# A change to a kernel

A Trainium2 kernel in raw Bass. Each change is traced through the code before it is run; then its result is given, and at the end why.

## The inputs

The reference program's inputs, by name, type and shape:

~~~text
L0_attn_x: float32 [8, 1024, 256]
L0_attn_phase: float32 [4, 256]
L0_attn_Wq: float32 [256, 1024]
L0_attn_bq: float32 [1024]
L0_attn_Wk: float32 [256, 1024]
L0_attn_bk: float32 [1024]
L0_attn_Wv: float32 [256, 1024]
L0_attn_bv: float32 [1024]
L0_attn_Wo: float32 [1024, 256]
L0_attn_bo: float32 [256]
L0_ffn_router_w: float32 [8, 256]
L0_ffn_router_b: float32 [8]
L0_ffn_temperature: float32 [1]
L0_ffn_wg: float32 [8, 256, 512]
L0_ffn_wp: float32 [8, 256, 512]
L0_ffn_wo: float32 [8, 512, 256]
~~~

## The kernel

This version passes the check below. Parts that the changes do not touch are left out, as marked.

~~~python
from contextlib import ExitStack
import concourse.bass as bass
from concourse import mybir
F32 = mybir.dt.float32
F32R = mybir.dt.float32r
I32 = mybir.dt.int32
ALU = mybir.AluOpType
ACT = mybir.ActivationFunctionType
AX = mybir.AxisListType
NB, S, D, H = 8, 1024, 256, 4
E, F = 8, 512
N = NB * S
NT = N // 128
NQ = NT // 4
NM = 2 * NT + E - 1
NW = NM + NM % 2
ITERS = 3
QE = 4
class Chain:
    def __init__(self, eng, sem):
        self.eng, self.sem, self.n = eng, sem, 0
    def __call__(self, ins):
        self.n += 1
        ins.then_inc(self.sem, 1)
        self.eng.wait_ge(self.sem, self.n)
def program(nc, x, phase, Wq, bq, Wk, bk, Wv, bv, Wo, bo, rw, rb, temp, wg, wp, wo, out):
    ctx = ExitStack()
    def sb(name, shape, dt=F32):
        return ctx.enter_context(nc.sbuf_tensor(name, shape, dt))
    def sem(name):
        return ctx.enter_context(nc.semaphore(name))
    with ctx:
        xf = x.rearrange("b s d -> (b s) d")
        of = out.rearrange("b s d -> (b s) d")
        xn_d = nc.dram_tensor("xn_d", [N, D], F32).ap()
        s_d = nc.dram_tensor("s_d", [N, D], F32).ap()
        u_d = nc.dram_tensor("u_d", [N, H * D], F32).ap()
        y_d = nc.dram_tensor("y_d", [2 * N + NM * 128, D], F32).ap()
        m_d = nc.dram_tensor("m_d", [128, 8192], F32).ap()
        brow_d = nc.dram_tensor("brow_d", [32, 128], F32).ap()
        WM = sb("WM", [128, 24576])
        X = WM[:, 0:NT * D].rearrange("p (n d) -> p n d", d=D)
        M_s = WM[:, 16384:24576].rearrange("p (k n) -> p k n", k=2)
        with nc.sbuf_tensor("OH", [128, 2048 + 16 * NW], F32R) as OH:
            pass
        AUX = sb("AUX", [128, 8192])
        Wv_s = AUX[:, 0:2048].rearrange("p (k n) -> p k n", k=2)
        WvT = AUX[:, 2048:4096].rearrange("p (c n) -> p c n", c=8)
        Wo_s = AUX[:, 4096:6144].rearrange("p (c n) -> p c n", c=8)
        bvT = AUX[:, 6144:6152]
        c4 = AUX[0:4, 6160:7184]
        big = [AUX[:, 512 * i:512 * i + 512] for i in range(12)]
        em = AUX[:, 6144:6144 + NM * 7]
        sm = [AUX[:, 7168 + 64 * i:7168 + 64 * i + 64] for i in range(14)]
        WH = sb("WH", [128, 2, 2048], F32R)
        WL = sb("WL", [128, 2, 2048], F32R)
        BR = sb("BR", [128, D])
        QT = WM[:, 0:16384].rearrange("p (x c n) -> p x c n", x=4, c=2)
        XB = sb("XB", [128, 4, D])
        XH = sb("XH", [128, 2, 512], F32R)
# ... lines 61 to 73 stand in the diff
        HS = AUX[:, 1536:2560].rearrange("p (a f) -> p a f", a=2)
        HT = AB[:, :, :].rearrange("p a (c n) -> p a c n", c=4)
        YS = AUX[:, 2560:3072].rearrange("p (a d) -> p a d", a=2)
        toks = AUX[:, 3072:3072 + NM].bitcast(I32)
        gidx = AUX[:, 3072 + NM:3072 + 2 * NM].bitcast(I32)
        rank1h = OH[:, 0:2048].rearrange("p (j r) -> p j r", r=128)
        tile1h = OH[:, 2048:2048 + 16 * NW].rearrange("p (j m) -> p j m", m=NW)
        seli = AUX[:, 6144:8192].rearrange("p (h i n) -> p h i n", h=H, i=4)
        dum_i = AUX[:, 4224:4224 + NM].bitcast(I32)
        dum = AUX[:, 4360:4360 + NM]
        cY1, cY2, cN, cX, cS = (AUX[:, 3072 + 1024 * i:4096 + 1024 * i].rearrange("p (i d) -> p i d", d=D)
# ... lines 85 to 87 left out
        upper = AUX[:, 8064:8192]
        bo_b = sb("bo_b", [128, D])
# ... lines 90 to 95 left out
        bqk = sb("bqk", [128, 2, 8])
        bcs = sb("bcs", [128, 2, 2, 8])
        rstd = sb("rstd", [128, NT])
        slot_m, slot_p, mark, gate = (big[11][:, 128 * i:128 * i + 128].rearrange("p (k n) -> p k n", k=2)
                                      for i in range(4))
        Wst = ((US[:, 0, :, :].rearrange("p c d -> p (c d)"), US[:, 1, :, :].rearrange("p c d -> p (c d)")),
               (XB[:, :, :].rearrange("p i d -> p (i d)"), XTJ[:, :, :, :].rearrange("p k j r -> p (k j r)")))
        eoff = sb("eoff", [128, NW], I32)
        iom_i = eoff
# ... lines 105 to 114 stand in the diff
        tmp_b = sb("tmp_b", [128, 2])
        eps = sb("eps", [128, 1])
# ... lines 117 to 123 stand in the diff
        st = UN[:, 1, 128:128 + 6 * NT].rearrange("p (n s) -> p n s", s=6)
        RT = AB
        RS = TM[:, :].rearrange("p (a n) -> p a n", a=2)
        ps = [ctx.enter_context(nc.psum_tensor(f"ps{i}", [128, 512], F32)) for i in range(8)]
        RING = ps[0:3]
        pXT, pS, pD = ps[3], ps[4:6], ps[7]
        def pM(n):
            return ps[6][:, 256 * (n % 2):256 * (n % 2) + 256] if n < 4 * QE else ps[6 + n % 2][:, 0:256]
        bT, bH, bP, bG = ps[4:8]
        mG, mP, mX, mH, mY = ps[0:2], ps[2:4], ps[4], ps[5], ps[6:8]
        s_wv, s_wo, s_qk, s_ph, s_sm = (sem(n) for n in ("s_wv", "s_wo", "s_qk", "s_ph", "s_sm"))
        s_x = [sem(f"s_x{i}") for i in range(NQ)]
        s_const = sem("s_const")
        s_io = sem("s_io")
        s_pc = sem("s_pc")
        s_vc, s_ac = sem("s_vc"), sem("s_ac")
        s_sinv, s_sina, s_trig = sem("s_sinv"), sem("s_sina"), sem("s_trig")
        s_c4d, s_b3, s_ub = (sem(n) for n in ("s_c4d", "s_b3", "s_ub"))
        s_wvt, s_wvtc, s_m, s_mc = sem("s_wvt"), sem("s_wvtc"), sem("s_m"), sem("s_mc")
        s_var, s_sd, s_xn = sem("s_var"), sem("s_sd"), sem("s_xn")
        s_rm, s_re = sem("s_rm"), sem("s_re")
        s_rt, s_rtc, s_r = sem("s_rt"), sem("s_rtc"), sem("s_r")
        s_sv, s_sa, s_sp = sem("s_sv"), sem("s_sa"), sem("s_sp")
        s_disp, s_eoff = sem("s_disp"), sem("s_eoff")
        s_dum, s_oa, s_ob, s_od, s_sel, s_gp = (sem(n) for n in ("s_dum", "s_oa", "s_ob", "s_od", "s_sel", "s_gp"))
        s_wgl, s_wol = sem("s_wgl"), sem("s_wol")
        s_xb, s_xt, s_xtc, s_xtd = sem("s_xb"), sem("s_xt"), sem("s_xtc"), sem("s_xtd")
        s_ch, s_ca, s_cd = sem("s_ch"), sem("s_ca"), sem("s_cd")
# ... lines 152 to 158 stand in the diff
            sem(n) for n in ("s_gt", "s_gtc", "s_u", "s_gr", "s_h", "s_ht", "s_htc", "s_dn", "s_ye"))
        s_y = [sem("s_y0"), sem("s_y1")]
        s_cl, s_cs, s_ct, s_cg, s_co = (sem(n) for n in ("s_cl", "s_cs", "s_ct", "s_cg", "s_co"))
        s_wsp, s_md, s_xtj, s_gi = (sem(n) for n in ("s_wsp", "s_md", "s_xtj", "s_gi"))
        s_ml = [sem(f"s_ml{j}") for j in range(4)]
# ... lines 164 to 180 stand in the diff
            v = ap[S * (q // 2):S * (q // 2) + S, :].rearrange("(h z i r) d -> z h r i d", h=H, z=2, i=4)
            return v[q % 2]
        def halves(q):
            h = 2 * (q % 2)
            v = xn_d[S * (q // 2):S * (q // 2) + S, :].rearrange("(z p h) d -> p h z d", z=2, h=H)
            return v[:, h:h + 2, :, :]
        u_out = u_d.rearrange("(q r j) n -> q j r n", r=128, j=4)
        u_in = u_d.rearrange("t (g d) -> (t g) d", g=H).rearrange("(x c p) d -> x p c d", c=4, p=128)
        @block.sync
        def _(e):
            e.dma_start(Wv_s, Wv.rearrange("(k p) n -> p k n", p=128)).then_inc(s_wv, 16)
            e.dma_start(Wo_s, Wo.rearrange("(c p) n -> p c n", p=128)).then_inc(s_wo, 16)
            for q in range(NQ):
                e.dma_start(X[:, 4 * q:4 * q + 4, :], blk(xf, q)).then_inc(s_x[q], 16)
# ... lines 195 to 201 left out
            for q in range(NQ):
# ... lines 203 to 211 left out
            for q in range(NQ):
# ... lines 213 to 217 left out
                e.dma_start(BR[16 * k:16 * k + 16, :], brow_d.rearrange("(x a) n -> x (a n)", a=2)).then_inc(s_b3, 16)
            e.dma_start(m_d, WM[:, 16384:24576]).then_inc(s_md, 16)
            def write_u(q, c):
                w = 8 * q + c
                j = c // 2
                e.wait_ge(s_ca, 24 * q + 16 + c + 1)
                e.dma_start(u_out[q, j, :, 512 * (c % 2):512 * (c % 2) + 512], UN[:, w % 3, :]).then_inc(s_uw[w % 3], 16)
            def load_u(n):
# ... lines 226 to 259 stand in the diff
                            e.dma_start(WM[:, 1024 * x:1024 * x + 1024].rearrange("p (k f) -> p k f", f=F),
                                        wg[x].rearrange("(k p) f -> p k f", p=128)).then_inc(s_wgl, 16)
                        for x in range(E):
                            e.dma_start(WM[:, 8192 + 1024 * x:9216 + 1024 * x].rearrange("p (c d) -> p c d", d=D),
                                        wo[x].rearrange("(c p) d -> p c d", p=128)).then_inc(s_wol, 16)
            def segment(q0, q1):
# ... lines 266 to 300 stand in the diff
            for j in range(4):
                cols = slice(1024 * j, 1024 * j + 1024)
                e.dma_start(M_s[:, :, cols], m_d.rearrange("p (k n) -> p k n", k=2)[:, :, cols]).then_inc(s_ml[j], 16)
# ... lines 304 to 312 stand in the diff
        def _(e):
            ch = Chain(e, s_pc)
            ch(e.memset(ident[:, :], 0.0))
            e.affine_select(out=ident[:, :], in_=ident[:, :], compare_op=ALU.not_equal, fill=1.0,
                            base=0, pattern=[[-1, 128]], channel_multiplier=1).then_inc(s_const, 1)
            ch(e.memset(ones[:, :], 1.0))
            e.affine_select(out=upper, in_=ones[:, :], compare_op=ALU.is_gt, fill=0.0,
                            base=0, pattern=[[1, 128]], channel_multiplier=-1).then_inc(s_const, 1)
            e.memset(eps[:, :], 1e-5).then_inc(s_const, 1)
            e.iota(iom_i[:, :], [[1, NW]], base=0, channel_multiplier=0)
            e.iota(ioe_i[:, :], [[-1, E]], base=E, channel_multiplier=0)
            e.iota(ior_i[:, :], [[1, 128]], base=0, channel_multiplier=0)
            ch(e.memset(eh[:, :, :], 0.0))
            e.affine_select(out=eh[:, :, :], in_=eh[:, :, :], compare_op=ALU.not_equal, fill=1.0,
                            base=0, pattern=[[-1, H], [1, H]], channel_multiplier=0)
# ... lines 328 to 330 left out
            for k in range(2):
                ins = e.iota(mark[:, k, :].bitcast(I32).rearrange("p (b h z) -> p b h z", b=NB, h=H),
                             [[8, NB], [1, H], [4, 2]], base=(64 << 7) + (k << 6),
                             channel_multiplier=1 << 7)
            e.drain().then_inc(s_io, 1)
            def xtj(q):
                e.wait_ge(s_xtd, 2 * q + 2)
                if q:
                    e.wait_ge(s_ch, 24 * q)
                for k in range(2):
                    e.tensor_tensor(XTJ[:, k, :, :],
                                    XH[:, k, :].bitcast(F32).rearrange("p (r j) -> p j r", j=4),
                                    XL[:, k, :].bitcast(F32).rearrange("p (r j) -> p j r", j=4),
                                    ALU.add).then_inc(s_xtj, 1)
            def marks(n):
                for k in range(2):
# ... lines 347 to 351 left out
                    e.tensor_scalar(rank1h[:, j % 16, :], ior_f, slot_p[:, k, n:n + 1], mark[:, k, n:n + 1],
                                    ALU.is_equal, ALU.mult).then_inc(s_oa, 1)
            xtj(0)
            xtj(1)
# ... lines 356 to 358 left out
            xtj(2)
            ch(e.iota(dum_i, [[1, NM]], base=2 * N + 256, channel_multiplier=NM))
# ... lines 361 to 363 left out
            xtj(3)
# ... lines 365 to 367 left out
            for q in range(NQ):
                e.wait_ge(s_x[q], 48)
            for m in range(NM + 5):
                if m < NM:
                    if m >= 2:
                        e.wait_ge(s_gt, m - 1)
                    e.indirect_dma_start(XG[:, m % 2, :], None, xn_d,
                                         bass.IndirectOffsetOnAxis(gidx[:, m:m + 1], 0)).then_inc(s_g[m % 2], 16)
                if m >= 5:
                    e.wait_ge(s_ye, m - 4)
                    e.indirect_dma_start(y_d, bass.IndirectOffsetOnAxis(toks[:, m - 5:m - 4], 0),
# ... lines 379 to 408 stand in the diff
            with nc.allow_non_contiguous_dma(reason="small transposed vectors"):
                e.dma_start(pht[:, :], phase.rearrange("h (c p) -> p (h c)", p=128)).then_inc(s_ph, 16)
                e.dma_start(bqk[:, 0, :], bq.rearrange("(c p) -> p c", p=128)).then_inc(s_ph, 16)
                e.dma_start(bqk[:, 1, :], bk.rearrange("(c p) -> p c", p=128)).then_inc(s_ph, 16)
                e.dma_start(bvT, bv.rearrange("(c p) -> p c", p=128)).then_inc(s_sm, 16)
                e.dma_start(bo_b[:, :], bo.partition_broadcast(128)).then_inc(s_sm, 16)
                for k in range(2):
                    e.dma_start(rwT[:, k, :], rw[:, 128 * k:128 * k + 128].rearrange("e p -> p e")).then_inc(s_sm, 16)
# ... lines 417 to 425 left out
            for i in range(16):
# ... lines 427 to 431 left out
                e.activation(M_s[:, k, :].rearrange("p (j g o) -> p j g o", j=4, g=4)[:, 2 * jp:2 * jp + 2, g, :],
# ... lines 433 to 448 left out
                else:
                    e.wait_ge(s_sv, 6 * it + (1, 2, 5)[k])
                e.activation(o, i, f).then_inc(s_sa, 1)
            def sink_end():
                e.wait_ge(s_sv, 6 * ITERS + 1)
                e.activation(ex, sc, ACT.Exp).then_inc(s_sa, 1)
            for it in range(ITERS):
                for k in range(4):
# ... lines 457 to 464 stand in the diff
                    e.wait_ge(s_ch, 24 * q - 8)
                    e.wait_ge(s_xtj, 2 * q)
                e.activation(XH[:, k, :], pXT[:, :], ACT.Copy).then_inc(s_xtc, 1)
            def segment(q0, q1):
                if q0 == 0:
                    xt(0, 0)
                    xt(0, 1)
                for q in range(q0, q1):
                    for c in range(24):
                        e.wait_ge(s_ch, 24 * q + c + 1)
                        b = RING[(24 * q + c) % 3][:, :]
                        if c < 16:
                            x, i = c // 8, c % 8
                            e.activation(QT[:, 2 * x, i % 2, :].rearrange("p (t h) -> p t h", h=H)[:, :, i // 2], b,
                                         ACT.Identity, bias=bcs[:, x, 0, i:i + 1],
                                         scale=trig[:, 0, i:i + 1]).then_inc(s_ca, 1)
                        else:
# ... lines 482 to 484 left out
                            e.activation(UN[:, w % 3, :], b, ACT.Copy).then_inc(s_ca, 1)
                        if 24 * q + c in side:
                            side[24 * q + c]()
                        if (q, c) in silus:
                            silu(silus[q, c])
                        if q + 1 < q1 and c in (17, 20):
                            xt(q + 1, c // 20)
                    for i in range(4):
                        n = 4 * q + i
                        e.wait_ge(s_sub, n + 1)
                        e.activation(SE[:, n % 2, :], SS[:, n % 2, :], ACT.Exp, scale=1.0 / 16).then_inc(s_exp, 1)
                        if i == 1 and (q, 24) in silus:
                            silu(silus[q, 24])
                if q1 == NQ:
                    silu(NQ - 1)
# ... lines 500 to 534 left out
            segment(QE, NQ)
        @block.tensor
        def _(e):
# ... lines 538 to 575 left out
            def rmm(i):
# ... lines 577 to 579 left out
                for k in range(2):
                    mm = e.matmul(ps[i % 3][0:E, 0:256], rwT[:, k, :], RT[:, i % 2, 256 * k:256 * k + 256],
                                  start=(k == 0), stop=(k == 1))
                mm.then_inc(s_rm, 1)
            def rtr(i):
                e.wait_ge(s_re, i + 1)
                for n in range(2):
                    o = 8 * (2 * i + n)
                    mm = e.transpose(bG[:, o:o + 8], RS[0:E, i % 2, 128 * n:128 * n + 128], ident[0:E, 0:E])
# ... lines 589 to 599 left out
            def sink(it, k):
# ... lines 601 to 603 left out
                elif k == 1:
# ... lines 605 to 637 left out
                        for h in range(2):
                            mm = e.matmul(pS[n % 2][:, 128 * c:128 * c + 128], QT[:, x, h, col:col + 128],
                                          QT[:, 2 + x, h, col:col + 128], start=(x == h == 0), stop=(x == h == 1))
                mm.then_inc(s_s, 1)
            def mix(n):
                e.wait_ge(s_atc, n + 1)
                e.wait_ge(s_ub, n + 1)
                if n >= 1:
# ... lines 646 to 652 stand in the diff
                    e.wait_ge(s_oa, 3 * (j // 4) + min(j % 4, 2) + 1)
                    e.wait_ge(s_ob, 2 * (j // 4) + (2 if j % 4 == 3 else 1))
                    e.matmul(pD[:, 0:NW], rank1h[:, j % 16, :], tile1h[:, j % 16, :],
                             start=(j == 0), stop=(j == 2 * NT - 1)).then_inc(s_od, 1)
            def weigh():
                e.wait_ge(s_sel, 1)
                gv = gate.rearrange("p k (b h z) -> p k b h z", b=NB, h=H)
                for i in range(4):
                    for h in range(H):
# ... lines 662 to 664 left out
            def segment(q0, q1):
                if q0 == 0:
                    xt(0, 0)
                    xt(0, 1)
                for q in range(q0, q1):
                    e.wait_ge(s_xtc, 2 * q + 2)
                    e.wait_ge(s_xtd, 2 * q + 2)
                    for c in range(24):
                        b = ring(24 * q + c)
                        if c < 16:
                            for k in range(2):
                                for w, xx in ((WH, XH), (WH, XL), (WL, XH)):
                                    mm = e.matmul(b[:, :], w[:, k, 128 * c:128 * c + 128], xx[:, k, :],
                                                  start=(k == 0 and w is WH and xx is XH), stop=(k == 1 and w is WL))
                        else:
# ... lines 680 to 683 left out
                            a = c - 16
                            if q == QE and a % 2 == 0:
                                e.wait_ge(s_ml[a // 2], 16)
                            for k in range(2):
                                mm = e.matmul(b[:, :], XTJ[:, k, a // 2, :], M_s[:, k, 512 * a:512 * a + 512],
                                              start=(k == 0), stop=(k == 1))
                        mm.then_inc(s_ch, 1)
                        if 24 * q + c in side:
# ... lines 692 to 699 stand in the diff
                    e.wait_ge(s_cd, 16 * q + 16)
                    if q == 1:
                        e.wait_ge(s_disp, 1)
                    for i in range(4):
                        n = 4 * q + i
                        scores(n)
                        if q == 1:
                            mix(n - 4)
                if q1 == QE:
                    weigh()
                for i in range(4):
                    mix(4 * q1 - 4 + i)
# ... lines 712 to 741 left out
            def down(m):
                if m == 0:
                    e.wait_ge(s_wol, 16 * E)
# ... lines 745 to 751 left out
            e.wait_ge(s_wgl, 32 * E)
            e.wait_ge(s_eoff, 1)
            e.wait_ge(s_gi, 1)
            e.wait_ge(s_pm, 4 * QE)
# ... lines 756 to 769 left out
            segment(QE, NQ)
        @block.vector
        def _(e):
# ... lines 773 to 778 left out
            ch(e.tensor_scalar(t0, pht[:, :], 0.15915494309189535, None, ALU.mult))
            ch(e.tensor_scalar(t0, t0, MAGIC, None, ALU.add))
            ch(e.tensor_scalar(t0, t0, -MAGIC, None, ALU.add))
            ch(e.scalar_tensor_tensor(r, t0, -TWO_PI_HI, pht[:, :], ALU.mult, ALU.add))
            ch(e.scalar_tensor_tensor(r, t0, -TWO_PI_LO, r, ALU.mult, ALU.add))
            ch(e.tensor_scalar(r, r, -PI, PI, ALU.max, ALU.min))
            ch(e.scalar_tensor_tensor(t2, r, -1.0, r, ALU.mult, ALU.max))
            e.tensor_scalar(t2, t2, -1.0, 1.5707963267948966, ALU.mult, ALU.add).then_inc(s_sinv, 1)
            e.wait_ge(s_sina, 1)
            for a in range(2):
                for b in range(2):
                    ins = e.tensor_tensor(bcs[:, a, b, :], bqk[:, a, :], trig[:, b, :], ALU.mult)
            ins.then_inc(s_trig, 1)
            e.wait_ge(s_const, 1)
            e.tensor_reduce(maskt[:, :], ident[:, :].rearrange("p (t h) -> p t h", h=H), AX.X, ALU.add)
            ch(e.tensor_reduce(maskr[:, :], ident[:, :].rearrange("p (r a) -> p r a", a=16), AX.X, ALU.add))
            ch(e.tensor_reduce(mask8[:, :], maskt[:, :].rearrange("p (a t) -> p t a", t=8), AX.X, ALU.add))
            for q in range(NQ):
# ... lines 797 to 802 left out
            ch(e.tensor_scalar(mean[:, :], mean[:, :], 0.5, None, ALU.mult))
            ch(e.scalar_tensor_tensor(rstd[:, :], rstd[:, :], 0.25, rstd[:, :], ALU.mult, ALU.mult))
            ch(e.tensor_tensor(tA[:, :], st[:, :, 2], st[:, :, 5], ALU.add))
            e.wait_ge(s_const, 3)
            e.scalar_tensor_tensor(tA[:, :], tA[:, :], 1.0 / D, rstd[:, :], ALU.mult, ALU.add).then_inc(s_var, 1)
            e.wait_ge(s_sd, 1)
            ch(e.reciprocal(rstd[:, :], tA[:, :]))
            def routed(i):
# ... lines 811 to 813 left out
                e.tensor_copy(RS[0:E, i % 2, :], ps[i % 3][0:E, 0:256]).then_inc(s_re, 1)
            for n in range(NT):
                e.tensor_scalar(X[:, n, :], X[:, n, :], mean[:, n:n + 1], rstd[:, n:n + 1],
                                ALU.subtract, ALU.mult).then_inc(s_xn, 1)
# ... lines 818 to 829 left out
            m64, s64, l64, cm, cmx, dg, cs = sm[0:7]
            def ne(a):
                return a.rearrange("p (n e) -> p n e", e=E)
            def bie(a):
                return a.rearrange("p (b i e) -> p b i e", b=NB, i=8)
            def over_e(a):
                return a[:, :, None].broadcast_to([128, NT, E])
            def over_n(a):
                return a[:, None, :].broadcast_to([128, NT, E])
            def over_i(a):
                return a.rearrange("p (b e) -> p b e", e=E)[:, :, None, :].broadcast_to([128, NB, 8, E])
            side = {}
            e.wait_ge(s_sm, 16 * 6)
            e.wait_ge(s_c4d, 16 * 4)
# ... lines 844 to 850 stand in the diff
            ch(e.tensor_scalar(tmp_b[:, 0:1], tmp_b[:, 0:1], 0.1, None, ALU.max))
            e.wait_ge(s_r, NT // 2)
            ch(e.tensor_tensor(ne(sc), ne(bG[:, :]), over_n(rb_b[:, :]), ALU.add))
            ch(e.reciprocal(tmp_b[:, 1:2], tmp_b[:, 0:1]))
            ch(e.tensor_scalar(sc, sc, tmp_b[:, 1:2], None, ALU.mult))
            def sink(it, k):
                if k == 0:
                    ch(e.tensor_reduce(m64, ne(sc), AX.X, ALU.max))
                    e.tensor_tensor(ne(t), ne(sc), over_e(m64), ALU.subtract).then_inc(s_sv, 1)
                elif k == 1:
                    e.wait_ge(s_sa, 4 * it + 1)
                    e.tensor_reduce(s64, ne(ex), AX.X, ALU.add).then_inc(s_sv, 1)
                elif k == 2:
# ... lines 864 to 867 left out
                elif k == 3:
                    e.wait_ge(s_sp, 3 * it + 1)
                    ch(e.tensor_reduce(cmx[0:64, 0:1], bP[0:64, 0:128], AX.X, ALU.max))
                    e.tensor_scalar(dg[0:64, :], ident[0:64, 0:64], cmx[0:64, 0:1], None, ALU.mult).then_inc(s_sv, 1)
                elif k == 4:
                    e.wait_ge(s_sp, 3 * it + 2)
                    e.tensor_tensor(bie(t), bie(sc), over_i(bP[:, 256:320]), ALU.subtract).then_inc(s_sv, 1)
                elif k == 5:
                    e.wait_ge(s_sa, 4 * it + 3)
                    e.tensor_reduce(cs, ex.rearrange("p (b i e) -> p b e i", b=NB, i=8), AX.X,
# ... lines 878 to 891 left out
            def top(g, v, f, oh):
                ch(e.tensor_reduce(v, ne(g), AX.X, ALU.max))
                ch(e.tensor_tensor(ne(t), ne(g), over_e(v), ALU.is_equal))
                ch(e.tensor_tensor(ne(t), ne(t), over_n(ioe[:, :]), ALU.mult))
                ch(e.tensor_reduce(f, ne(t), AX.X, ALU.max))
                ch(e.tensor_tensor(ne(oh), over_n(ioe[:, :]), over_e(f), ALU.is_equal))
            def gates():
# ... lines 899 to 902 left out
                ch(e.tensor_tensor(ne(ex), ne(ex), over_e(m64), ALU.mult))
            def top1():
                top(ex, v1, f1, oh1)
                ch(e.scalar_tensor_tensor(sc, oh1, -4.0, ex, ALU.mult, ALU.add))
            def top2():
# ... lines 908 to 912 left out
                e.tensor_tensor(gate[:, 0, :], v1, rec, ALU.mult)
                e.tensor_tensor(gate[:, 1, :], v2, rec, ALU.mult)
            def place():
                e.wait_ge(s_sp, 3 * ITERS + 1)
                ch(e.tensor_copy(tT.rearrange("p (e n) -> p e n", e=E), bP[:, :].rearrange("p (n e) -> p e n", e=E)))
                ch(e.tensor_tensor_scan(cum, one, tT, 0.0, ALU.mult, ALU.add))
                ch(e.tensor_tensor(t, cum, tT, ALU.subtract))
                c8 = cum.rearrange("p (e n) -> p e n", e=E)[:, :, NT - 1]
                e8 = t.rearrange("p (e n) -> p e n", e=E)[:, :, 0]
# ... lines 922 to 926 left out
                ch(e.tensor_tensor_scan(tend, one[:, 0:8], ntf, 0.0, ALU.mult, ALU.add))
                ch(e.tensor_tensor(tst, tend, ntf, ALU.subtract))
                ch(e.scalar_tensor_tensor(off, tst, 128.0, e8, ALU.mult, ALU.subtract))
                ch(e.tensor_tensor(ne(pos), ne(bG[:, :]), t.rearrange("p (e n) -> p n e", e=E), ALU.add))
                ch(e.tensor_tensor(ne(pos), ne(pos), over_n(off), ALU.add))
                e.wait_ge(s_io, 2)
                ch(e.tensor_scalar(mark.bitcast(I32), mark.bitcast(I32), 16, None, ALU.logical_shift_left))
                for k, oh in enumerate((oh1, oh2)):
                    p = sm[13].bitcast(I32)
                    ch(e.tensor_tensor(t, oh, pos, ALU.mult))
                    ch(e.tensor_reduce(m64, ne(t), AX.X, ALU.add))
                    ch(e.tensor_copy(p, m64))
                    lo, hi = tT[:, 0:64].bitcast(I32), tT[:, 64:128].bitcast(I32)
# ... lines 940 to 950 left out
                e.tensor_scalar(eoff[:, 0:NM], iom[:, :], 1024.0, None, ALU.mult).then_inc(s_eoff, 1)
# ... lines 952 to 959 left out
            def g4(a, n):
                return a[:, n % 2, :].rearrange("p (c g) -> p c g", g=H)
            diag = maskt[:, None, :, None].broadcast_to([128, 4, 32, H])
            def soft_a(n):
                e.wait_ge(s_s, n + 1)
                e.tensor_tensor(TM[:, :].rearrange("p (c t g) -> p c t g", c=4, g=H),
                                pS[n % 2][:, :].rearrange("p (c t g) -> p c t g", c=4, g=H), diag,
                                ALU.mult).then_inc(s_sm1, 1)
                e.wait_ge(s_sm1, n + 1)
                ch(e.tensor_reduce(g4(SS, n), TM[:, :].rearrange("p (c t g) -> p c g t", c=4, g=H), AX.X, ALU.add))
                ch(e.tensor_reduce(sx[:, 0, :], g4(SS, n), AX.X, ALU.max))
                e.tensor_tensor(g4(SS, n), g4(SS, n), sx[:, 0, :, None].broadcast_to([128, 4, 4]),
                                ALU.subtract).then_inc(s_sub, 1)
            def soft_b(n):
# ... lines 974 to 985 stand in the diff
                ch(e.tensor_reduce(AH[:, :].rearrange("p (c h) -> p c h", h=H),
                                   AC[:, 1, :].rearrange("p (c t h) -> p c h t", c=4, h=H), AX.X, ALU.add))
                if n >= 2:
                    e.wait_ge(s_mx, n - 1)
                e.tensor_tensor(AT[:, n % 2, :].rearrange("p (c r h) -> p c r h", c=4, h=H),
                                AH[:, :].rearrange("p (c h) -> p c h", h=H)[:, :, None, :]
                                .broadcast_to([128, 4, 8, H]),
# ... lines 993 to 1011 stand in the diff
                e.wait_ge(s_disp, 1)
                for g in range(NT // 2):
                    if 4 * g // 3 == u:
                        if g >= 4:
                            e.wait_ge(s_od, 4 * g - 12)
                        e.tensor_tensor(tile1h[:, 4 * (g % 4):4 * (g % 4) + 4, :].rearrange("p (n k) m -> p n k m", k=2),
                                        iom_f[:, None, None, :].broadcast_to([128, 2, 2, NW]),
                                        slot_m[:, :, 2 * g:2 * g + 2].rearrange("p k n -> p n k")[:, :, :, None]
                                        .broadcast_to([128, 2, 2, NW]), ALU.is_equal).then_inc(s_ob, 1)
                        e.tensor_scalar(rank1h[:, (4 * g + 3) % 16, :], ior_f, slot_p[:, 1, 2 * g + 1:2 * g + 2],
                                        mark[:, 1, 2 * g + 1:2 * g + 2], ALU.is_equal, ALU.mult).then_inc(s_ob, 1)
            def listed():
# ... lines 1024 to 1026 left out
                wi, hi, lo = (AUX[:, 2048 + NW * i:2048 + NW * i + NM].bitcast(I32) for i in range(3))
                e.tensor_scalar(none, pD[:, 0:NM], 0.0, None, ALU.is_equal)
                ch(e.tensor_scalar(wi, pD[:, 0:NM].bitcast(I32), 16, None, ALU.arith_shift_right))
                e.tensor_tensor(none, none, dum, ALU.mult)
# ... lines 1031 to 1036 left out
                ch(e.tensor_copy(toks, ids))
                e.tensor_scalar(gidx, toks, N - 1, None, ALU.bitwise_and).then_inc(s_gi, 1)
                for h in range(H):
                    ins = e.tensor_tensor(seli[:, h, :, :].rearrange("p i (r a) -> p (i r) a", a=H),
                                          ident[:, :, None].broadcast_to([128, 128, H]),
                                          eh[:, h, None, :].broadcast_to([128, 128, H]), ALU.mult)
                ins.then_inc(s_sel, 1)
            def segment(q0, q1):
                xt(q0, 0)
# ... lines 1046 to 1053 stand in the diff
                            e.tensor_scalar(QT[:, 2 * x + 1, i % 2, :].rearrange("p (t h) -> p t h", h=H)[:, :, i // 2],
                                            RING[(24 * q + c) % 3][:, :], bqk[:, x, i:i + 1], trig[:, 1, i:i + 1],
                                            ALU.add, ALU.mult).then_inc(s_cd, 1)
# ... lines 1057 to 1066 stand in the diff
                            early(silus[q, c - 1])
                        if q + 1 < q1 and c in (17, 20):
                            xt(q + 1, c // 20)
                    if q == QE - 1:
                        listed()
                    if q == 1:
                        spread(0)
                        spread(1)
                        biased(0)
                        biased(1)
                    for i in range(4):
                        n = 4 * q + i
# ... lines 1079 to 1085 stand in the diff
                            if i < 2:
                                spread(i + 2)
                                biased(i + 2)
                    soft_b(4 * q + 3)
                n = 4 * q1 - 4
                spread(n)
                biased(n)
                spread(n + 1)
                biased(n + 1)
                for i in range(4):
                    mixed(n + i)
                    if i < 2:
                        spread(n + i + 2)
                        biased(n + i + 2)
# ... lines 1100 to 1102 left out
            for m in range(NM):
# ... lines 1104 to 1106 left out
                e.tensor_tensor(HS[:, m % 2, :], GR[:, :], mP[m % 2][:, :], ALU.mult).then_inc(s_h, 1)
            segment(QE, NQ)
# ... lines 1109 to 1111 left out
def kernel(**inputs):
# ... lines 1113 to 1122 left out
    o = nc.dram_tensor("out_0_dram", (NB, S, D), _mybir.dt.float32, kind="ExternalOutput").ap()
    program(nc, *args, o)
    r = _run(nc, [arrays], core_ids=[0])
    return r.results[0]["out_0_dram"]
~~~

## The check

Each version is built for the chip and then run in the instruction-level simulator with its race detector on. The run must end, and the outputs must be finite and agree with the reference within bounds. A version can fail by a data race, a semaphore race, a deadlock, NaN or inf, wrong values, a read of memory that it has not written, or a refusal by the build. The simulator fills memory that was never written with NaN and refuses most reads of bytes that still belong to an earlier tile.

## Change 1, to the kernel above

~~~diff
--- before.py
+++ after.py
@@ -61,13 +61,14 @@
         XL = sb("XL", [128, 2, 512], F32R)
         XTJ = sb("XTJ", [128, 2, 4, 128])
         UN = sb("UN", [128, 3, 512])
-        US = sb("US", [128, 2, 4, D])
+        US = sb("US", [128, 3, 4, D])
         TM = sb("TM", [128, 512])
         AB = sb("AB", [128, 2, 512])
         AT = sb("AT", [128, 2, 128])
         AC = sb("AC", [128, 2, 128])
         AH = sb("AH", [128, 16])
-        RO = sb("RO", [128, 2, D])
+        RO = AUX[:, 4496:5008].rearrange("p (a d) -> p a d", a=2)
+        RO8 = AUX[:, 0:2048].rearrange("p (a d) -> p a d", d=D)
         XG = AUX[:, 0:512].rearrange("p (a d) -> p a d", a=2)
         XGT = AUX[:, 512:1024].rearrange("p (a k n) -> p a k n", a=2, k=2)
         GR = AUX[:, 1024:1536]
@@ -105,10 +106,10 @@
         iom = big[10][:, 0:NM]
         iom_f = big[10][:, 136:136 + NW]
         ior_f = big[10][:, 272:400]
-        ior_i = sb("ior_i", [128, 128], I32)
+        ior_i = UN[:, 0, 0:128].bitcast(I32)
         eh = sb("eh", [128, H, H])
         GP = sb("GP", [128, 4, 2, NQ])
-        ioe_i = sb("ioe_i", [128, E], I32)
+        ioe_i = UN[:, 0, 128:136].bitcast(I32)
         ioe = sb("ioe", [128, E])
         rwT = sb("rwT", [128, 2, E])
         rb_b = sb("rb_b", [128, E])
@@ -117,7 +118,7 @@
         i8 = sb("i8", [128, 2, E], I32)
         SS = sb("SS", [128, 2, 16])
         SE = sb("SE", [128, 2, 16])
-        SA = sb("SA", [128, 8, 16])
+        SA = sb("SA", [128, 4, 16])
         sx = sb("sx", [128, 3, 4])
         mean = UN[:, 1, 0:NT]
         tA = UN[:, 1, 64:64 + NT]
@@ -152,7 +153,7 @@
         s_s, s_sm1, s_sub, s_exp, s_atc, s_mx, s_ro = (
             sem(n) for n in ("s_s", "s_sm1", "s_sub", "s_exp", "s_atc", "s_mx", "s_ro"))
         s_uw = [sem(f"s_uw{i}") for i in range(3)]
-        s_us = [sem("s_us0"), sem("s_us1")]
+        s_us = [sem(f"s_us{i}") for i in range(3)]
         s_rs = [sem("s_rs0"), sem("s_rs1")]
         s_g = [sem("s_g0"), sem("s_g1")]
         s_gt, s_gtc, s_u, s_gr, s_h, s_ht, s_htc, s_dn, s_ye = (
@@ -164,17 +165,17 @@
         s_o = sem("s_o")
         s_sa2, s_pm = sem("s_sa2"), sem("s_pm")
         block = ctx.enter_context(nc.Block())
-        items = [0, 1, QE]
-        for k in range(2, QE):
-            items += [k, QE - 1 + k]
-        items += range(2 * QE - 1, NQ)
-        order = {q: k for k, q in enumerate(items)}
-        loads = {q: sum(8 if p < QE else 7 for p in items[:k + 1]) for k, q in enumerate(items)}
-        silus = {(QE, 17): 0, (QE, 24): 1}
-        for k in range(2, QE):
-            silus[QE - 1 + k, 24] = k
-        for q in range(QE, NQ - 1):
-            silus[q + 1, 8 if q < 2 * QE - 1 else 2] = q
+        loads = {q: sum(8 if p < QE else 7 for p in range(q + 1)) for q in range(NQ)}
+        silus = {(4, 13): 0, (4, 24): 1, (5, 4): 2, (5, 18): 3, (6, 2): 4, (6, 24): 5}
+        for q in range(6, NQ - 1):
+            silus[q + 1, 18] = q
+        def ro(n):
+            return RO[:, n % 2, :] if n < 4 * QE else RO8[:, (n - 4 * QE) % 8, :]
+        def cs(q):
+            if q < NQ - 1:
+                return cY1, cY2, cN, cX
+            return [M_s[:, i // 2, 2048 * (i % 2):2048 * (i % 2) + 1024].rearrange("p (i d) -> p i d", d=D)
+                    for i in range(4)]
         def blk(ap, q):
             return ap[512 * q:512 * q + 512, :].rearrange("(i p) d -> p i d", p=128)
         def rows(ap, q):
@@ -226,34 +227,36 @@
                 w = 8 * (n // 4) + 8
                 for i in range(3):
                     e.wait_ge(s_uw[i], 16 * ((w - i + 2) // 3))
-                if n >= 2:
-                    e.wait_ge(s_mx, n - 1)
-                e.dma_start(US[:, n % 2, :, :], u_in[n]).then_inc(s_us[n % 2], 16)
+                if n >= 3:
+                    e.wait_ge(s_mx, n - 2)
+                e.dma_start(US[:, n % 3, :, :], u_in[n]).then_inc(s_us[n % 3], 16)
             def store_r(n):
-                e.wait_ge(s_pm, n + 1)
-                e.dma_start(s_d[128 * n:128 * n + 128, :], RO[:, n % 2, :]).then_inc(s_rs[n % 2], 16)
+                if n < 4 * QE:
+                    e.wait_ge(s_pm, n + 1)
+                    e.dma_start(s_d[128 * n:128 * n + 128, :], ro(n)).then_inc(s_rs[n % 2], 16)
             def store_c(q):
                 if q < QE:
                     e.wait_ge(s_co, q + 1)
                 else:
                     e.wait_ge(s_ro, 4 * (q - QE) + 4)
                 for h in range(H):
-                    e.dma_start(rows(of, q)[h], cX[h:128:4]).then_inc(s_o, 16)
+                    e.dma_start(rows(of, q)[h], cs(q)[3][h:128:4]).then_inc(s_o, 16)
             def load_c(q):
-                yield e.dma_start(cY1, blk(y_d, q)).then_inc(s_cl, 16)
-                yield e.dma_start(cY2, blk(y_d[N:2 * N, :], q)).then_inc(s_cl, 16)
-                yield e.dma_start(cN, blk(xn_d, q)).then_inc(s_cl, 16)
+                y1, y2, xn, xx = cs(q)
+                e.dma_start(y1, blk(y_d, q)).then_inc(s_cl, 16)
+                e.dma_start(y2, blk(y_d[N:2 * N, :], q)).then_inc(s_cl, 16)
+                e.dma_start(xn, blk(xn_d, q)).then_inc(s_cl, 16)
                 if q < QE:
-                    yield e.dma_start(cS, blk(s_d, q)).then_inc(s_cl, 16)
-                e.wait_ge(s_o, 64 * order[q])
+                    e.dma_start(cS, blk(s_d, q)).then_inc(s_cl, 16)
+                if q < NQ - 1:
+                    e.wait_ge(s_o, 64 * q)
                 for h in range(H):
-                    yield e.dma_start(cX[h:128:4], rows(xf, q)[h]).then_inc(s_cl, 16)
+                    e.dma_start(xx[h:128:4], rows(xf, q)[h]).then_inc(s_cl, 16)
             def results(q, q1):
                 for n in range(4 * q - 4, 4 * q):
-                    if n % 4 < 2:
-                        load_u(n + 2)
-                    if n < 4 * QE:
-                        store_r(n)
+                    if n % 4 == 0:
+                        load_u(n + 3)
+                    store_r(n)
                     if q == QE == q1 and n % 4 == 1:
                         e.wait_ge(s_s, 4 * QE)
                         for x in range(E):
@@ -266,35 +269,36 @@
                 for q in range(q0, q1):
                     if q + 1 < NQ:
                         load_xb(q + 1)
-                    if q > q0 and q != 1:
-                        results(q, q1)
-                    ld = iter(())
-                    if QE < q:
-                        store_c(q - 1)
-                        ld = load_c(q - QE + 1 if q < 2 * QE - 1 else q)
+                    if q >= QE:
+                        k = 2 * (q - QE) if q < QE + 2 else q - 2
+                        store_c(k)
+                        load_c(k + 1)
                     for c in range(8):
                         write_u(q, c)
-                        if q == QE and c == 2:
-                            store_c(0)
-                            ld = load_c(1)
-                        for _ in range(2):
-                            next(ld, None)
-                    for _ in ld:
-                        pass
+                        if q > q0 and q != 1:
+                            if c == 1:
+                                load_u(4 * q - 1)
+                            elif c in (3, 5, 7):
+                                store_r(4 * q - 4 + (c - 3) // 2)
                     if q == 1:
                         results(q, q1)
-                    load_u(4 * q)
-                    load_u(4 * q + 1)
-                    if QE <= q < 2 * QE - 1:
-                        store_c(q - QE + 1)
-                        for _ in load_c(q):
-                            pass
+                    for i in range(3):
+                        load_u(4 * q + i)
+                    if q > q0 and q != 1:
+                        store_r(4 * q - 1)
+                    if q in (QE, QE + 1):
+                        k = 2 * (q - QE) + 1
+                        store_c(k)
+                        load_c(k + 1)
                 if q1 == QE:
                     e.wait_ge(s_md, 16)
                     for x in range(E):
                         e.dma_start(WM[:, 16384 + 1024 * x:17408 + 1024 * x].rearrange("p (k f) -> p k f", f=F),
                                     wp[x].rearrange("(k p) f -> p k f", p=128)).then_inc(s_wgl, 16)
-                results(q1, q1)
+                if q1 == QE:
+                    results(q1, q1)
+                else:
+                    load_u(4 * q1 - 1)
             segment(0, QE)
             e.wait_ge(s_u, NM)
             e.wait_ge(s_y[(NM - 3) % 2], 16 * ((NM - 3) // 2 + 1))
@@ -304,9 +308,11 @@
             for i in range(2):
                 e.wait_ge(s_rs[i], 16 * 2 * QE)
                 e.wait_ge(s_y[i], 16 * ((NM - i + 1) // 2))
-            for _ in load_c(0):
-                pass
+            load_c(0)
             segment(QE, NQ)
+            e.wait_ge(s_ch, 24 * NQ)
+            load_c(NQ - 1)
+            store_c(NQ - 2)
             store_c(NQ - 1)
             e.wait_ge(s_o, 64 * NQ)
         @block.gpsimd
@@ -379,30 +385,38 @@
                                          YS[:, (m - 5) % 2, :], None).then_inc(s_y[(m - 5) % 2], 16)
             def total(q):
                 e.wait_ge(s_cl, 16 * loads[q])
-                for k, y in enumerate((cY1, cY2)):
+                y1, y2, xn, _ = cs(q)
+                for k, y in enumerate((y1, y2)):
                     ch(e.tensor_tensor(y, y, GP[:, :, k, q, None].broadcast_to([128, 4, D]), ALU.mult))
-                ch(e.tensor_tensor(cY1, cY1, cY2, ALU.add))
-                e.tensor_tensor(cY1, cY1, cN, ALU.add).then_inc(s_ct, 1)
+                ch(e.tensor_tensor(y1, y1, y2, ALU.add))
+                e.tensor_tensor(y1, y1, xn, ALU.add).then_inc(s_ct, 1)
             def result(n):
-                r, i = RO[:, n % 2, :], n % 4
+                r, i = ro(n), n % 4
+                _, y2, _, xx = cs(n // 4)
                 e.wait_ge(s_pm, n + 1)
-                e.wait_ge(s_cg, order[n // 4] + 1)
-                ch(e.tensor_tensor(r, r, cY2[:, i, :], ALU.mult))
-                e.tensor_tensor(cX[:, i, :], r, cX[:, i, :], ALU.add).then_inc(s_ro, 1)
+                e.wait_ge(s_cg, n // 4 + 1)
+                ch(e.tensor_tensor(r, r, y2[:, i, :], ALU.mult))
+                e.tensor_tensor(xx[:, i, :], r, xx[:, i, :], ALU.add).then_inc(s_ro, 1)
+            def finish(q):
+                for n in range(4 * q, 4 * q + 4):
+                    result(n)
             e.wait_ge(s_gp, 2)
-            for q in range(QE, NQ + 1):
-                if q > QE:
-                    total(q - 1)
+            xtj(4)
+            total(0)
+            total(1)
+            total(2)
+            xtj(5)
+            total(3)
+            total(4)
+            xtj(6)
+            finish(4)
+            total(5)
+            finish(5)
+            for q in range(7, NQ + 1):
                 if q < NQ:
                     xtj(q)
-                if q > QE:
-                    for n in range(4 * q - 4, 4 * q):
-                        result(n)
-                if q == QE:
-                    total(0)
-                    total(1)
-                elif q < 2 * QE - 1:
-                    total(q - QE + 1)
+                total(q - 1)
+                finish(q - 1)
         @block.scalar
         def _(e):
             ch = Chain(e, s_ac)
@@ -457,8 +471,9 @@
                     side[13 * it + (1, 3, 9, 12)[k]] = lambda it=it, k=k: sink(it, k)
             side[13 * ITERS + 1] = sink_end
             def silu(q):
-                e.wait_ge(s_ct, order[q] + 1)
-                e.activation(cY2, cY1, ACT.Silu).then_inc(s_cg, 1)
+                e.wait_ge(s_ct, q + 1)
+                y1, y2, _, _ = cs(q)
+                e.activation(y2, y1, ACT.Silu).then_inc(s_cg, 1)
             def xt(q, k):
                 e.wait_ge(s_xt, 2 * q + k + 1)
                 if q:
@@ -646,7 +661,7 @@
                     e.wait_ge(s_pm, n if n <= 4 * QE else n - 1)
                 for c in range(4):
                     mm = e.matmul(pM(n)[32 * c:32 * c + 32, :],
-                                  AT[:, n % 2, 32 * c:32 * c + 32], US[:, n % 2, c, :], start=True, stop=True)
+                                  AT[:, n % 2, 32 * c:32 * c + 32], US[:, n % 3, c, :], start=True, stop=True)
                 mm.then_inc(s_mx, 1)
             def place(u):
                 for j in range(3 * u, min(3 * u + 3, 2 * NT)):
@@ -692,8 +707,8 @@
                             side[24 * q + c]()
                         if 2 <= q < QE and 24 * q + c >= 51:
                             place(24 * q + c - 51)
-                        if q > q0 and q != 1 and c in (4, 7, 10, 13):
-                            mix(4 * q - 5 + c // 3)
+                        if q > q0 and q != 1 and c in (16, 19, 21, 23):
+                            mix(4 * q - 4 + (16, 19, 21, 23).index(c))
                         if q + 1 < q1 and c in (17, 20):
                             xt(q + 1, c // 20)
                     e.wait_ge(s_ca, 24 * q + 16)
@@ -844,7 +859,7 @@
             e.wait_ge(s_mc, 18)
             e.wait_ge(s_io, 1)
             ch(e.tensor_copy(iom[:, :], iom_i[:, 0:NM]))
-            ch(e.tensor_copy(ioe[:, :], ioe_i[:, :]))
+            ch(e.tensor_copy(ioe[:, :], ioe_i))
             ch(e.tensor_copy(iom_f, iom_i[:, :]))
             ch(e.tensor_copy(ior_f, ior_i[:, :]))
             ch(e.memset(one, 1.0))
@@ -974,12 +989,12 @@
                 e.wait_ge(s_exp, n + 1)
                 ch(e.tensor_reduce(sx[:, 1, :], g4(SE, n), AX.X, ALU.add))
                 ch(e.reciprocal(sx[:, 2, :], sx[:, 1, :]))
-                e.tensor_tensor(SA[:, n % 8, :].rearrange("p (c g) -> p c g", g=H), g4(SE, n),
+                e.tensor_tensor(SA[:, n % 4, :].rearrange("p (c g) -> p c g", g=H), g4(SE, n),
                                 sx[:, 2, :, None].broadcast_to([128, 4, 4]), ALU.mult).then_inc(s_sa2, 1)
             def spread(n):
                 e.wait_ge(s_sa2, n + 1)
                 ch(e.tensor_tensor(AC[:, 0, :].rearrange("p (c t g) -> p c t g", c=4, g=H),
-                                   SA[:, n % 8, :].rearrange("p (c g) -> p c g", g=H)[:, :, None, :]
+                                   SA[:, n % 4, :].rearrange("p (c g) -> p c g", g=H)[:, :, None, :]
                                    .broadcast_to([128, 4, 8, H]),
                                    mask8[:, None, :, None].broadcast_to([128, 4, 8, H]), ALU.mult))
                 ch(e.transpose(AC[:, 1, :], AC[:, 0, :]))
@@ -993,19 +1008,18 @@
                                 maskr[:, None, :, None].broadcast_to([128, 4, 8, H]),
                                 ALU.mult).then_inc(s_atc, 1)
             def biased(n):
-                e.wait_ge(s_us[n % 2], 16 * (n // 2 + 1))
-                u = US[:, n % 2, :, :]
+                e.wait_ge(s_us[n % 3], 16 * (n // 3 + 1))
+                u = US[:, n % 3, :, :]
                 e.tensor_tensor(u, u, BR[:, None, :].broadcast_to([128, 4, D]), ALU.add).then_inc(s_ub, 1)
             def mixed(n):
                 e.wait_ge(s_mx, n + 1)
-                if n >= 2:
-                    e.wait_ge(s_rs[n % 2], 16 * min(n // 2, 2 * QE))
-                if n >= 4 * QE + 2:
-                    e.wait_ge(s_ro, n - 4 * QE - 1)
-                e.tensor_tensor(RO[:, n % 2, :], pM(n), bo_b[:, :],
-                                ALU.add).then_inc(s_pm, 1)
+                if 2 <= n < 4 * QE:
+                    e.wait_ge(s_rs[n % 2], 16 * (n // 2))
+                if n >= 4 * QE + 8:
+                    e.wait_ge(s_ro, n - 4 * QE - 7)
+                e.tensor_tensor(ro(n), pM(n), bo_b[:, :], ALU.add).then_inc(s_pm, 1)
             def early(k):
-                e.wait_ge(s_cg, order[k] + 1)
+                e.wait_ge(s_cg, k + 1)
                 ch(e.tensor_tensor(cS, cS, cY2, ALU.mult))
                 e.tensor_tensor(cX, cS, cX, ALU.add).then_inc(s_co, 1)
             def marks(u):
@@ -1046,8 +1060,6 @@
                 xt(q0, 1)
                 for q in range(q0, q1):
                     for c in range(24):
-                        if q > q0 and q != 1 and c in (0, 3, 6, 9):
-                            spread(4 * q - 4 + c // 3)
                         if c < 16:
                             e.wait_ge(s_ca, 24 * q + c + 1)
                             x, i = c // 8, c % 8
@@ -1057,10 +1069,13 @@
                         if 24 * q + c in side:
                             side[24 * q + c]()
                         if q > q0 and q != 1:
-                            if c in (1, 4, 7, 10):
-                                biased(4 * q - 4 + c // 3)
-                            if c in (5, 8, 11, 14):
-                                mixed(4 * q - 5 + c // 3)
+                            n = 4 * q - 4
+                            if c in (17, 20, 22, 23):
+                                mixed(n + (17, 20, 22, 23).index(c))
+                            if c in (3, 16, 18, 21):
+                                spread(n + (3, 16, 18, 21).index(c))
+                            if c in (11, 16, 18, 21):
+                                biased(n + (11, 16, 18, 21).index(c))
                         if 2 <= q < QE and 24 * q + c >= 48:
                             marks(24 * q + c - 48)
                         if silus.get((q, c - 1), QE) < QE:
@@ -1079,7 +1094,7 @@
                         soft_a(n)
                         if i:
                             soft_b(n - 1)
-                        if i == 2 and (q, 24) in silus:
+                        if i == 2 and silus.get((q, 24), QE) < QE:
                             early(silus[q, 24])
                         if q == 1:
                             mixed(i)
~~~

### Trace

1. Hunks in order.
 - `US` grows to 3 slots. `RO` moves to AUX 4496:5008, and `RO8` is new at AUX 0:2048.
 - `ior_i` and `ioe_i` move into UN slot 0.
 - `SA` shrinks from 8 to 4 slots. `s_us` becomes 3 semaphores.
 - `loads` and `silus` are rewritten, `order` goes, `ro(n)` and `cs(q)` arrive. The last block uses M_s as its combine buffers.
 - Sync: `load_u`, `store_r`, `load_c`, `results` and `segment` are reordered, with a new tail.
 - Pool: `total`/`result`/`finish` order changes. Scalar: `silu` uses `cs`.
 - Tensor: mixes move to c = 16, 19, 21, 23. Vector: `spread`, `biased` and `mixed` move, and their waits change.

2. Space per partition. Change: US +4096, RO -2048, ior_i -512, ioe_i -32, SA -256, so +1248 bytes.
 - Large tensors: WM 98304, AUX 32768, WH and WL 32768, XB/XH/XL/XTJ 16384, UN 6144, US 12288, TM 2048, AB 4096, AT and AC 2048, BR and bo_b 2048, AH 64: 208960.
 - Printed small ones (bqk 64, bcs 128, rstd 256, eoff 544, eh 64, GP 512, ioe 32, rwT 64, rb_b 32, i8 64, SS 128, SE 128, SA 256, sx 48, tmp_b 8, eps 4): 2332, giving 211292.
 - The Trainium skill's SBUF page gives about 208 KiB usable, which leaves about 1,500 bytes for ident, ones, the masks, pht, php and trig. Two 512-byte squares plus about 416 bytes of masks and vectors would fit. Lines 85 to 87 and 90 to 95 are left out, so this stays a tight estimate.

3. Is UN slot 0 overwritten before `ior_i` is read? Pool writes it and Vector copies it after `e.wait_ge(s_io, 1)` in its prologue. Scalar first writes `UN[:, 0, :]` at q=0, c=16. That result needs ring slots released by Vector's `s_cd`, which rises only after the prologue. `mean`, `tA` and `st` live in slot 1. No clash among the printed lines.

4. Does `RO` at 4496:5008 collide? NM = 135, so `dum` ends at 4495 and OH's reused space ends at 4224. Router buffers `big[8]` and `big[9]` cover the range, but `mixed(0)` comes at the end of q=1, and it needs PE's mix, which follows `e.wait_ge(s_disp, 1)`.
 - cY2 (4096:5120) also overlaps. `load_c(0)` comes after `e.wait_ge(s_rs[i], 16 * 2 * QE)` = 128; n<16 gives 8 stores per parity, exactly 128. Every RO store has finished by then.
 - `none` and `ids` in `listed` are not printed.

5. `RO8` overlays XG, XGT, GR and part of HS. The first write is `mixed(16)` at q=5, c=17, after `s_mx` 17. PE issued that mix after the expert loop, whose matmuls are the last readers. Reuse: `mixed(24)` waits `s_ro >= 1`, hence `result(16)`; `mixed(63)` waits 40, hence `result(55)`. The slots match (n-16)%8.

6. `SA[n % 4]`: in q=1, spreads 0 and 1 precede the loop. `soft_b(4)` follows `spread(0)`, `soft_b(6)` follows `spread(2)` and `soft_b(7)` follows `spread(3)`. For q=2, spreads 4..7 fall at c=3, 16, 18, 21, before `soft_b(8)`. Each spread waits `s_sa2` and its read is chained, so four slots suffice.

7. `US[n % 3]`: `load_u(n)` waits `s_mx >= n-2`, so mix(n-3) has read the slot. Loads into one slot are serial, so `16 * (n // 3 + 1)` is exact.
 - Trip q=1: loads 0..2 come from q=0; `load_u(3)` waits mx 1, from mix(0). `biased(3)` at i=1 follows `mixed(0)`.
 - Trip q=3's end: loads 12..14, then `load_u(15)` waits mix(12). `biased(15)` comes after `mixed(13)`. Consistent.

8. Middle trip q=2, hunting a cycle.
 - PE mix(4) at c=16 needs `spread(4)` (c=3) and `biased(4)` (c=11). Sync issues `load_u(7)` after write_u(2,1), waiting mx 5; `biased(7)` sits at c=21.
 - mix(5) at c=19 needs Vector c=16 and `mixed(4)` at c=17. mix(6) at 21 needs `mixed(5)` at 20. mix(7) at 23 needs `mixed(6)` at 22.
 - `mixed(6)` needs `s_rs[0]` 48, that is `store_r(4)`, issued after write_u(2,3), which needs Scalar c=19. `mixed(7)` needs `store_r(5)`, after write_u(2,5).
 - Scalar's c=23 reuses the slot of write 4, issued after `store_r(4)`. Every edge points back to earlier work. PE's `place(c-51)` at c=19 needs Vector marks only up to its c=16.

9. Segment two, first trips.
 - `load_c(0)` gives 8 DMAs; `total(0)` waits 128. `silu(0)` at (4,13), `early(0)` at c=14, so sync passes `store_c(0)` and issues `load_c(1)`. `silu(1)` at (4,24) runs after exp 1; `early(1)` at i=2; then `store_c(1)`, `load_c(2)`.
 - Pool's `total(2)` precedes `xtj(5)`; load 2 is issued at q=4's end, so `xtj(5)` does arrive for q=5's c>=16.
 - q=5: `silu(2)` at 4, `early(2)` at 5, `load_c(3)`, `silu(3)` at 18, `early(3)` at 19, then `load_c(4)`.
 - q=6: Pool `total(4)`, `xtj(6)`, `finish(4)` needs cg 5 from (6,2); then sync's `store_c(4)` (ro 4) and `load_c(5)`; `silu(5)` at (6,24). The guard `silus.get((q, 24), QE) < QE` keeps Vector from an `early(5)`.
 - q=7: `store_c(5)` needs ro 8, satisfied by `finish(5)` from q=6's mixes. `silu(6)` at (7,18) needs `total(6)`, whose load opens that trip.

10. Last trip: q=15 runs `store_c(13)`, `load_c(14)`; `silu(14)` at (15,18). Afterwards `load_u(63)` waits mx 61, then `s_ch` 384, then `load_c(15)`. Could its `s_cl` increments meet `total(14)`'s wait? PE's c=22 needs the ring slot Scalar frees at c=19, after `silu(14)`, which waits ct 15. So `total(14)` has already passed. Other loads follow `s_co` or `s_ro` of the previous block, with `loads` 8 or 7 each, which agrees.

11. M_s as buffers: the four slices are WM ranges last read by q=15's matmuls, and `s_ch` 384 covers these. `total(15)` and `result(60..63)` use the same `cs(15)`. `store_c(15)` waits ro 48; the final `s_o` is 64*16, from sixteen store_c calls. Vector's local `cs` shadows the helper only there, and Vector never calls it. Pool touches SBUF alone.

12. PSUM: mix(n) still waits `s_pm` n (or n-1 from n=17 with alternating banks), and `mixed` waits `s_mx`. No new pair meets in a bank.

13. Weighing. The riskiest new access is `load_c(NQ - 1)` into M_s ahead of `store_c(NQ - 2)`; `e.wait_ge(s_ch, 24 * NQ)` closes it for both data and `s_cl`. What remains open is the unprinted space and the unprinted router temporaries. The forecast is a pass.

Verdict before the run: it passes the check (chance of passing: 84 in 100).

### Result

The version passed the check.

## Why change 1 passed

A near version failed with a data race:

~~~text
RaceCondition: Single-core race (core 0)
READ(AUX) without proper synchronization with prior op WRITE(AUX) which is Pool instruction #433, but this READ is only synchronized with Pool instructions through #431.
Prior Instruction I-2475 :  PL TensorTensor wait:S[s_pc]>=27 out=[dt.float32@AUX_set+6144:[[8192, 128], [1, 256]]] in=[dt.float32@AUX_set+1024:[[8192, 128], [1, 256]], dt.float32@AUX_set+6144:[[8192, 128], [1, 256]]] op=AluOpType.add  update:S[s_ro]++1
[cut]
~~~

From that version to this one:

~~~diff
--- before.py
+++ after.py
@@ -1095,5 +1095,5 @@
                         if i:
                             soft_b(n - 1)
-                        if i == 2 and (q, 24) in silus:
+                        if i == 2 and silus.get((q, 24), QE) < QE:
                             early(silus[q, 24])
                         if q == 1:
~~~

The easiest place to break was the boundary between combine blocks 0–3, which Vector finishes in `early`, and later blocks, which Pool finishes in `result`. The new `silus` holds `(6, 24): 5`. Formerly every key ending in 24 carried a block below QE = 4 (blocks 1, 2, 3), so `(q, 24) in silus` was harmless there.

`if i == 2 and silus.get((q, 24), QE) < QE:` rejects 5, so at q=6 Vector skips block 5 and, apart from the DMAs of `load_c(5)` and `store_c(5)`, only `finish(5)` touches its `cX`.

The near version has the old test, so Vector runs `early(5)`. It waits `s_cg` 6, which reaches back through `silu(5)` and `s_ct` 6 to the last add of `total(5)`. The blamed write goes to AUX+6144, which is `cX[:, 0, :]`. Its input at AUX+1024 is `RO8` slot 4, so it is the add of `result(20)`. That is two Pool instructions after `total(5)` ends, matching #431 and #433. The reader is cut from the message; `cX` in `early(5)` is the likely one.

The deciding rule, from the code and message: a wait on `s_cg` for block q covers Pool only through `total(q)`, not through that block's own `result` calls. On the shown schedule the pass leaves no such pair; it settles nothing about a chip.

The trace in hindsight. The forecast was right. Step 9 decided it: it quotes the guard that "keeps Vector from an `early(5)`", though without the collision with `result(20)`, and step 13 ranks `load_c(NQ - 1)` as riskiest instead. Step 8 writes "PE's `place(c-51)` at c=19"; the call is `place(24 * q + c - 51)`, which at q=2 is `place(16)`, and the conclusion about Vector's c=16 stands. Step 5 calls the expert loop's matmuls the last readers of the overlaid ranges; `GR` is read by Vector's multiply into `HS`, whose last `s_h` PE waits for with `e.wait_ge(s_h, NM)` before its second segment, and `mixed` waits for the `s_mx` of that segment's mixes, so that conclusion stands too. The space sum (208960 + 2332 = 211292) and the semaphore counts recount correctly. Step 2 rested on left-out lines for the remaining bytes, about 1,500, step 3 on the left-out `ring`, and step 4 on the left-out temporaries of `listed`. The pass settles that the build finds room and that the checker sees no clash there.

To carry over. When a schedule table gains entries for blocks that another engine finishes, check every test that asks only whether a key is present, and see which engine's last write its wait really covers.
